# A change to a kernel

A Trainium2 kernel in raw Bass. Each change is traced through the code before it is run; then its result is given, and at the end why.

## The inputs

From the reference program:

~~~python
kernel_name = 'mk_adaln_d1_jaxref_r4_33bfbf'
_drawn_inputs = setup_inputs
def setup_inputs(seed: int=0):
    np.random.seed(seed)
    _w = jnp.asarray
    def _L0_attn_setup():
        import jax, jax.numpy as jnp
        import numpy as np
        EPS = 1.1920929e-07
        def _rms(x):
            return x * jax.lax.rsqrt(jnp.mean(x * x, axis=-1, keepdims=True) + EPS)
        key = jax.random.key(seed)
        k0, k1, k2, k3 = jax.random.split(key, 4)
        B, S, D, DFF = (4, 512, 512, 2048)
        x = jax.random.normal(k0, (B, S, D), dtype=jnp.float32)
        w_qkv = jax.random.normal(k1, (3 * D, D), dtype=jnp.float32) * 0.02
        w_swiglu = jax.random.normal(k2, (2 * DFF, D), dtype=jnp.float32) * 0.02
        w_out = jax.random.normal(k3, (D, DFF), dtype=jnp.float32) * 0.02
        return {'x': x, 'w_qkv': w_qkv, 'w_swiglu': w_swiglu, 'w_out': w_out}
    _L0_attn_in = _L0_attn_setup()
    def _L0_ffn_setup():
        import jax, jax.numpy as jnp
        import numpy as np
        K = 2
        def gelu(v):
            return jax.nn.gelu(v, approximate=False)
        key = jax.random.key(seed)
        ks = jax.random.split(key, 10)
        B, S, D, H, E = (4, 512, 512, 256, 8)
        SH = 2 * H
        u = lambda k_, shape, b: jax.random.uniform(k_, shape, jnp.float32, -b, b)
        return {'x': jax.random.normal(ks[0], (B, S, D), jnp.float32), 'gate_w': u(ks[1], (D, E), 1.0 / D), 'w1': u(ks[2], (E, D, H), 1.0 / D), 'b1': u(ks[3], (E, H), 1.0 / np.sqrt(D)), 'w2': u(ks[4], (E, H, D), 1.0 / H), 'b2': u(ks[5], (E, D), 1.0 / np.sqrt(H)), 'shared_w1': u(ks[6], (D, SH), 1.0 / D), 'shared_b1': u(ks[7], (SH,), 1.0 / np.sqrt(D)), 'shared_w2': u(ks[8], (SH, D), 1.0 / SH), 'shared_b2': u(ks[9], (D,), 1.0 / np.sqrt(SH))}
    _L0_ffn_in = _L0_ffn_setup()
    _L0_c = _w((lambda *s: np.random.randn(*s).astype(np.float32) * 0.05)(2, 512))
    _L0_wmod = _w((lambda *s: np.random.randn(*s).astype(np.float32) * 0.05)(512, 6 * 512) * 512 ** (-0.5))
    _d = {'L0_attn_x': _L0_attn_in['x'], 'L0_attn_w_qkv': _L0_attn_in['w_qkv'], 'L0_attn_w_swiglu': _L0_attn_in['w_swiglu'], 'L0_attn_w_out': _L0_attn_in['w_out'], 'L0_ffn_gate_w': _L0_ffn_in['gate_w'], 'L0_ffn_w1': _L0_ffn_in['w1'], 'L0_ffn_b1': _L0_ffn_in['b1'], 'L0_ffn_w2': _L0_ffn_in['w2'], 'L0_ffn_b2': _L0_ffn_in['b2'], 'L0_ffn_shared_w1': _L0_ffn_in['shared_w1'], 'L0_ffn_shared_b1': _L0_ffn_in['shared_b1'], 'L0_ffn_shared_w2': _L0_ffn_in['shared_w2'], 'L0_ffn_shared_b2': _L0_ffn_in['shared_b2'], 'L0_c': _L0_c, 'L0_wmod': _L0_wmod}
    _x0 = _d['L0_attn_x']
    _d['L0_attn_x'] = jax.random.normal(jax.random.fold_in(jax.random.key(seed), 1), (2, 2048, 512), dtype=_x0.dtype)
    del _x0
    return _d
def setup_inputs(seed=0):
    import zlib
    import numpy as np
    out = dict(_drawn_inputs(seed))
    spreads = {}
    factors = {'L0_attn_w_qkv': 8.0,
     'L0_attn_w_swiglu': 8.0,
     'L0_attn_w_out': 8.0,
     'L0_ffn_gate_w': 170.887,
     'L0_ffn_w1': 200.0,
     'L0_ffn_b1': 200.0,
     'L0_ffn_w2': 187.852,
     'L0_ffn_b2': 200.0,
     'L0_ffn_shared_w1': 200.0,
     'L0_ffn_shared_b1': 200.0,
     'L0_ffn_shared_w2': 200.0,
     'L0_ffn_shared_b2': 200.0}
    for name, (base, spread) in spreads.items():
        noise = np.random.default_rng([zlib.crc32(name.encode()), seed]).standard_normal(out[name].shape)
        drawn = base * np.exp(spread * noise) if base else spread * noise
        out[name] = jnp.asarray(drawn.astype(out[name].dtype))
    for name, factor in factors.items():
        out[name] = (out[name] * factor).astype(out[name].dtype)
    return out
~~~

## The kernel

This version passes the check below. Parts that the changes do not touch are left out, as marked.

~~~python
from collections import namedtuple
from contextlib import ExitStack
import math
import concourse.bass as bass
from concourse import mybir
F32 = mybir.dt.float32
F32R = mybir.dt.float32r
I32 = mybir.dt.int32
U32 = mybir.dt.uint32
ALU = mybir.AluOpType
ACT = mybir.ActivationFunctionType
AX_X = mybir.AxisListType.X
P = 128
TT = 512
LN_EPS = 1e-05
# ... lines 16 to 18 left out
RSQRT_MAGIC = 0x5F3759DF
EXP_LN_SET = "natural_log_exp_and_others"
SILU_SET = "silu_and_others"
GELU_SET = "gelu_and_others"
KB = 1024
# ... lines 24 to 27 left out
def build(nc, x_tok, c, wmod, w_qkv, w_swi, w_sh, w_exp, b1s, b1r, b2p, b2s, gate_w, ident, tri, rank, tokid, ebase,
          thr, jota, steps, dues, jcol_in, list0, zrows, out):
    N, D = x_tok.shape
    NT = N // TT
    NC = D // P
    NB_SEQ = c.shape[1] // NC
    T_SEQ = NT // NB_SEQ
    E = gate_w.shape[1] // NC
    NSUB = TT // P
    NG = N // P
    G_SEQ = NG // NB_SEQ
    H = b1r.shape[1] // E
    HC = H // P
    QKV_W = NC * P
    SWI_W = w_swi.shape[2]
    CHW = NC * TT
    LAST = NT - 1
    NB = w_swi.shape[0] // 2
    NB_S = w_sh.shape[0]
    MOE_W = w_sh.shape[2]
# ... lines 48 to 55 left out
    QKV0, B0, C0, S0, R0 = 0, 4, 12, 20, 24
# ... lines 57 to 67 left out
    with ctx:
        def at(name, kb, shape, dt=F32):
            return nc.alloc_sbuf_tensor_at(name, shape, dt, offset=BASE + int(kb * KB))
        def sem(name):
            return ctx.enter_context(nc.semaphore(name))
        def sems(suffix, names):
            return namedtuple("Sems", names)(*[sem(f"{n}_{suffix}") for n in names.split()])
        w_blk = at("w_blk", 32, [P, NB, 2, SWI_W], F32R)
        w_shr = at("w_shr", 96, [P, NB_S, 2, MOE_W], F32R)
        w_all = at("w_all", 0, [P, E * EXP_W], F32R)
        e_t, W_t, kv_sum, den_t = [[at(f"{n}{i}", 4 * k + 2 * i, [P, D]) for i in range(2)]
                                   for k, n in enumerate(("e_t", "W_t", "kv_sum", "den_t"))]
# ... lines 80 to 86 stand in the diff
        tab_g = at("tab_g", 16, [P, NSLOT, E])
        tab_h = at("tab_h", 18.25, [P, NSLOT, E])
# ... lines 89 to 94 left out
        raw = [at(f"raw{i}", 128 + 6 * i, [P, SWI_W]) for i in range(2)]
# ... lines 96 to 99 left out
        xr = at("xr", 164, [P, 2 * NSUB, D])
        xc_hi = at("xc_hi", 180, [P, 2, D], F32R)
        xc_lo = at("xc_lo", 184, [P, 2, D], F32R)
# ... lines 103 to 109 stand in the diff
        s_t = at("s_t", 176, [P, 2, TT])
        s_hi = at("s_hi", 180, [P, 3, TT], F32R)
        s_lo = at("s_lo", 186, [P, 3, TT], F32R)
        ga_t = [at(f"ga_t{q}", 192 + 2 * q, [P, D]) for q in range(NB_SEQ)]
# ... lines 114 to 138 left out
        def sm(name, shape, dt=F32):
            n = 4
            for s in shape[1:]:
                n *= s
            t = nc.alloc_sbuf_tensor_at(name, shape, dt, offset=BASE + small[0])
            small[0] += (n + 31) // 32 * 32
            assert small[0] <= SIZE
            return t
# ... lines 147 to 150 left out
        due_t = at("due_t", 198.875, [P, 3, NSLOT], I32)
        mean_w = sm("mean_w", [P, P])
        tri_t = sm("tri_t", [P, P])
        ident_t = sm("ident_t", [P, P])
        tab_at = small[0]
        tab = nc.alloc_sbuf_tensor_at("tab", [P, 2, NSLOT], I32, offset=BASE + tab_at)
        c_t = sm("c_t", [P, NC * NB_SEQ])
        c_e = sm("c_e", [P, NC * NB_SEQ])
# ... lines 159 to 164 stand in the diff
        ms_a = sm("ms_a", [P, 2, 2])
        sd_a = sm("sd_a", [P, 2, 2])
        rk_a = sm("rk_a", [P, 2, 2])
        u_a = sm("u_a", [P, 2])
        a_a = sm("a_a", [P, 2])
        y0_a = sm("y0_a", [P, 2])
        b_a = sm("b_a", [P, 2])
        eps_t = sm("eps_t", [P, 3])
        eps_ln, eps_rms, seed_shift = eps_t[:, 0:1], eps_t[:, 1:2], eps_t[:, 2:3]
        gw_t = sm("gw_t", [P, NC * E])
        rank_t = sm("rank_t", [P, E])
# ... lines 176 to 181 left out
        var_t = sm("var_t", [P, NSUB])
        half_t = sm("half_t", [P, NSUB], I32)
        rstd = sm("rstd", [P, NSUB])
        sqv = sm("sqv", [P, NSUB])
# ... lines 186 to 188 left out
        m1, m2, fst, th = [sm(n, [P, NSUB]) for n in ("m1", "m2", "fst", "th")]
        pos_f = sm("pos_f", [P, NT * NSUB, 2])
        pos = sm("pos", [P, NSUB * 2], U32)
        dues_t = at("dues_t", 27, [P, 3, NSLOT])
        jcol = sm("jcol", [P, 1])
        blk_t = sm("blk_t", [P, 1], U32)
        pay = sm("pay", [P, NSUB, 2, 2])
        lg_rows = at("lg_rows", 196, [E, TT])
        nt_e = sm("nt_e", [P, E])
        cum_e = sm("cum_e", [P, E])
        bank = [ctx.enter_context(nc.psum_tensor(f"bank{i}", [P, TT], F32)) for i in range(8)]
# ... lines 200 to 218 stand in the diff
        n2 = sems("norm_2", "h_ok x1_ok tr_ok hT_ok logit_mm rows_ok lt_mm d_ok th_ok mask_ok rk_mm pos_ok gt_ok gt_tr gr_ok "
                         "cnt_mm tab_ok")
        lst_st = sem("lst_st")
        b_in, tb_in, gs_in = sem("b_in"), sem("tb_in"), sem("gs_in")
        b2_ok, g_st = sem("b2_ok"), sem("g_st")
        gi_in, gin_ok = sem("gi_in"), sem("gin_ok")
        lb_in, lb_tr, lb_ok = sem("lb_in"), sem("lb_tr"), sem("lb_ok")
        rw_in = [sem(f"rw_in{i}") for i in range(NR)]
        NA = 2
        sc_st = [sem(f"sc_st{i}") for i in range(NA)]
        settled, sc_go = sem("settled"), sem("sc_go")
        rt = sems("routed", "tr_ok xh_ok xl_ok up u1_ok u_ok gl_ok gt_ok gh_ok gl_lo dn og_ok gr_ok o_ok")
        PASS = {"b": 0, "c": 1, "s": 2}
        def ch(t, m):
            return t[:, m * TT:(m + 1) * TT]
        def rows(t):
            return t[:, :].rearrange("p (c n) -> p c n", c=NC)
# ... lines 236 to 243 stand in the diff
                return w_swi[j], w_blk[:, p, 0, :], w_blk[:, p, 1, :], SWI_W
            if i < R0:
                j = i - S0
                return w_sh[j], w_shr[:, j, 0, :], w_shr[:, j, 1, :], MOE_W
            e, part = (i - R0) // 2, (i - R0) % 2
            n = H if part == 0 else D
# ... lines 250 to 255 stand in the diff
        block = ctx.enter_context(nc.Block())
# ... lines 257 to 267 stand in the diff
                sp.dma_start(wmod_t[k % 3][:, :], wmod[MOD_ORDER[k]]).then_inc(wmod_in[k % 3], 16)
            def store_mod(k):
                sp.wait_ge(mod_row, k - 1)
                sp.dma_start(mod_dram[MOD_ORDER[k]], wmod_t[k % 3][0:NB_SEQ, 0:D]).then_inc(mod_st, 16)
            def store_y(g):
                sp.wait_ge(a.y_ok, g + 1)
                if g > 0:
                    sp.wait_ge(y_st, 16 * g)
                t, n = g // NSUB, g % NSUB
# ... lines 277 to 289 stand in the diff
            sp.wait_ge(gain_ok, NB_SEQ)
            sp.wait_ge(shift_ok, NB_SEQ)
            for q in range(NB_SEQ):
                sp.dma_start(mod_dram[V_CA, q:q + 1, :], gain_a[q][0:1, :]).then_inc(mod_st, 16)
                sp.dma_start(mod_dram[V_SA, q:q + 1, :], shift_a[q][0:1, :]).then_inc(mod_st, 16)
            sp.wait_ge(mod_mm, 4)
            load_wmod(3)
            load_wmod(4)
            for g in range(NG):
                if g + 2 * NSUB < NG:
                    sp.wait_ge(a.tr_ok, g + 1)
                    sp.wait_ge(xa_in, 16 * (2 + g))
                    sp.dma_start(xr[:, g % (2 * NSUB):g % (2 * NSUB) + 1, :],
                                 rows_of(g + 2 * NSUB)).then_inc(xa_in, 16)
# ... lines 304 to 307 left out
                if g == 3:
                    sp.wait_ge(mod_st, 16 * (2 * NB_SEQ + 2))
# ... lines 310 to 312 left out
                if g == 12:
                    sp.dma_start(list_dram, list0).then_inc(pad_st, 16)
                    sp.dma_start(h_dram[N:N + PADS, :], zrows).then_inc(pad_st, 16)
                    for dst, src in ((gw_t, gate_w), (b1s_t, b1s), (rank_t, rank), (tokid_t, tokid), (ebase_t, ebase)):
                        sp.dma_start(dst[:, :], src).then_inc(const_in, 16)
                if g == NG - 4:
                    sp.wait_ge(mod_st, 16 * (2 * NB_SEQ + 4))
                    sp.wait_ge(y_st, 16 * NSUB)
                    sp.dma_start(x_t[:, :], y_dram[0]).then_inc(x_in, 16)
            def load_r(src, t):
                sp.dma_start(r_t[:, :, :], tokens(src, t)).then_inc(r_in, 16)
# ... lines 324 to 430 left out
            for j in range(1, NSLOT):
                for d in range(1, NA):
                    if j >= d:
                        due = sp.value_load(due_t[0:1, d - 1, j:j + 1], min_val=16, max_val=16 * NSLOT)
                        sp.wait_ge(sc_st[(j - d) % NA], due)
                        sp.sem_inc(settled)
                if j >= NA:
                    sp.wait_ge(sc_st[j % NA], 16 * (j // NA))
                sp.sem_inc(sc_go)
            for s, n in ((y_st, 16 * NG), (pad_st, 32), (mod_st, 16 * (2 * NB_SEQ + 4)), (hT_st, 16 * NT), (x1_st, 16 * NT), (r_st, 16 * NT), (g_st, 16 * NT),
# ... lines 441 to 444 left out
        @block.gpsimd
        def _(pool):
# ... lines 447 to 453 stand in the diff
                if i >= R0:
                    src = src.rearrange("p (m n) -> p m n", n=hi.shape[2])
                nc.gpsimd.tensor_scalar(hi, src, 1.0, 1.0, ALU.mult, ALU.mult).then_inc(w_hi_ok, 1)
                pool.wait_ge(w_hi_ok, i + 1)
                nc.gpsimd.tensor_tensor(lo, src, hi.bitcast(F32), ALU.subtract).then_inc(w_ok, 1)
            def fetch(i):
                pool.wait_ge(w_ok, i - 1)
                src, _, _, n = piece_of(i)
                pool.dma_start(raw[i % 2][:, 0:n] if i < S0 else raw_4[i % 2][:, :], src).then_inc(raw_sw[i % 2], 16)
            pool.wait_ge(w_ok, B0)
            for i in range(B0, B0 + 2):
# ... lines 465 to 469 left out
            pool.wait_ge(a.mm, 3 * NG)
# ... lines 471 to 555 left out
        def _(pe):
# ... lines 557 to 570 left out
            def modulate(dst, k, lhs):
                pe.wait_ge(wmod_in[k % 3], 16 * (k // 3 + 1))
                for m in range(NC):
                    ins = nc.tensor.matmul(dst, lhs(m), wmod_t[k % 3][:, m * D:(m + 1) * D], start=(m == 0),
                                           stop=(m == NC - 1))
                ins.then_inc(mod_mm, 1)
            bank_w, bank_e, bank_kv, bank_h = bank[0:4]
            def turn_group(g):
                pe.wait_ge(a.h_ok, g + 1)
                if g > 0:
                    pe.wait_ge(a.lo_ok, g)
                if 3 <= g < 7:
                    pe.wait_ge(mod_row, g - 2)
                for m in range(NC):
                    ins = nc.tensor.transpose(bank_h[:, m * P:(m + 1) * P], xr[:, g % (2 * NSUB), m * P:(m + 1) * P],
                                              ident_t[:, :])
                ins.then_inc(a.tr_ok, 1)
            def project(g, k):
                i = 3 * g + k
                if k == 0:
                    pe.wait_ge(a.lo_ok, g + 1)
                if i >= 4:
                    g4, k4 = (i - 4) // 3, (i - 4) % 3
                    if k4 == 2:
# ... lines 595 to 605 stand in the diff
                ins.then_inc(a.mm, 1)
            def sums(g):
                pe.wait_ge(a.we_ok, 2 * g + 2)
                if g > 0:
                    pe.wait_ge(a.den_ok, g)
                for m in range(NC):
                    at_ = slice(m * P, (m + 1) * P)
                    ins = nc.tensor.matmul(bank_w[:, at_], w_t[g % 2][:, at_], tri_t[:, :], start=True, stop=True)
                ins.then_inc(a.cum, 1)
                for m in range(NC):
                    at_ = slice(m * P, (m + 1) * P)
                    ins = nc.tensor.transpose(bank_e[:, at_], e_t[g % 2][:, at_], ident_t[:, :])
                ins.then_inc(a.cum, 1)
                pe.wait_ge(a.kv_ok, g + 1)
                if g > 0:
                    pe.wait_ge(a.sum_ok, g)
                for m in range(NC):
                    at_ = slice(m * P, (m + 1) * P)
                    ins = nc.tensor.matmul(bank_kv[:, at_], kv_t[g % 2][:, at_], tri_t[:, :], start=True, stop=True)
                ins.then_inc(a.cum, 1)
            def same_rows(q):
                return lambda m: c_b[:, m * NB_SEQ + q, :]
# ... lines 628 to 646 stand in the diff
                if 1 <= g < 5:
                    pe.wait_ge(a.lo_ok, g + 2)
                    modulate(bank_h[0:NB_SEQ, :], g + 1, lambda m: c_t[:, m * NB_SEQ:(m + 1) * NB_SEQ])
            def up2(p, t, s):
                f = ffn[p]
                w = w_blk[:, place(s), :, :]
                if t == 0:
                    pe.wait_ge(w_ok, (B0 if p == "b" else C0) + s + 1)
                first = NC * (NT * PASS[p] + t) if s == 0 else None
                for half in range(2):
# ... lines 657 to 660 left out
                    from_x(bank[4 + o % 3][:, :], w, half * QKV_W, first if half == 0 else None).then_inc(f.up, 1)
            def up1(t, s):
                f = ffn["s"]
                if t == 0:
                    pe.wait_ge(w_ok, S0 + s + 1)
                if s >= 2:
                    pe.wait_ge(f.act_ok, NB_S * t + s - 1)
                from_x(bank[4 + s % 2][:, :], w_shr[:, s, :, :], 0, NC * (NT * PASS["s"] + t) if s == 0 else None).then_inc(f.up, 1)
            def down(p, t, s, w, col, nb):
# ... lines 670 to 672 left out
                for g in range(NSUB):
                    if s == 0:
# ... lines 675 to 678 left out
                        elif g == 0:
                            pe.wait_ge(a.den_ok, NG)
# ... lines 681 to 780 left out
            def slot_down(j, at_e):
# ... lines 782 to 786 left out
                for m in range(HC):
                    tok = slice(m * P, (m + 1) * P)
                    hi = w_all[:, bass.ds(at_e + 2 * MOE_W + m * 2 * D, D)]
                    lo = w_all[:, bass.ds(at_e + 2 * MOE_W + m * 2 * D + D, D)]
# ... lines 791 to 841 left out
            for j in range(NSLOT):
# ... lines 843 to 848 left out
                slot_down(j, at_e[j])
                if j + 3 < NSLOT:
# ... lines 851 to 858 stand in the diff
                n_chain[0] += 1
                ins.then_inc(act_chain, 1)
                act.wait_ge(act_chain, n_chain[0])
            def split(ready, count):
# ... lines 863 to 875 stand in the diff
                    act.wait_ge(a.mm, 3 * (g - 1))
                nc.scalar.activation(xc_hi[:, g % 2, :], bank[3][:, :], ACT.Copy).then_inc(a.hi_ok, 1)
            def square_h(g):
                act.wait_ge(a.h_ok, g + 1)
# ... lines 880 to 885 stand in the diff
                act.wait_ge(a.ms_ok, 2 * g + k)
                nc.scalar.activation(junk[1][:, :], bank[4 + i % 4][:, :], ACT.Square,
                                     accum_out=ms_a[:, g % 2, k:k + 1]).then_inc(a.ms_ok, 1)
            def seed(g):
                act.wait_ge(a.ms_ok, 2 * g + 2)
                act.wait_ge(a.r_ok, g // NSUB + 1)
                then(nc.scalar.activation(sd_a[:, g % 2, :], ms_a[:, g % 2, :], ACT.Ln, bias=eps_rms,
                                          scale=r2_a[:, g // NSUB % 2, g % NSUB:g % NSUB + 1]))
                nc.scalar.activation(sd_a[:, g % 2, :], sd_a[:, g % 2, :], ACT.Exp, scale=-0.5).then_inc(a.seed_ok, 1)
            def exponential(g, k, dst):
                i = 3 * g + k
                act.wait_ge(a.rk_ok, g + 1)
                if g >= 2:
                    act.wait_ge(a.cum, 3 * (g - 2) + k + 1)
                    act.wait_ge(a.kv_ok, g - 1)
                nc.scalar.activation(dst[g % 2][:, :], bank[4 + i % 4][:, :], ACT.Exp,
                                     scale=rk_a[:, g % 2, k:k + 1]).then_inc(a.we_ok, 1)
            def sum_kv(g):
                act.wait_ge(a.cum, 3 * (g + 1))
                act.wait_ge(a.sum_ok, g)
                if g >= 2:
                    act.wait_ge(a.y_ok, g - 1)
                if g % G_SEQ == 0:
                    ins = nc.scalar.activation(kv_sum[g % 2][:, :], bank[2][:, :], ACT.Copy)
                else:
                    for m in range(NC):
                        at_ = slice(m * P, (m + 1) * P)
                        ins = nc.scalar.activation(kv_sum[g % 2][:, at_], bank[2][:, at_], ACT.Identity,
                                                   bias=kv_sum[(g - 1) % 2][:, (m + 1) * P - 1:(m + 1) * P])
                ins.then_inc(a.sum_ok, 1)
            def reciprocal(g):
                act.wait_ge(a.den_ok, g + 1)
                act.wait_ge(a.y_ok, g)
                then(nc.scalar.activation(rec_t[:, :], den_t[g % 2][:, :], ACT.Ln, scale=SEED_SCALE))
                nc.scalar.activation(rec_t[:, :], rec_t[:, :], ACT.Exp, scale=-1.0,
                                     bias=seed_shift).then_inc(a.rec_ok, 1)
# ... lines 922 to 948 stand in the diff
                if 1 <= g < 5:
                    take_row(g + 1)
                if g == NG - 2:
                    split(x_in, 16)
            def block_bc(p, t, s):
                f = ffn[p]
                act.wait_ge(f.up, 2 * (NB * t + s) + 1)
                nc.scalar.activation(act_t[:, s % 2, :], bank[4 + 2 * s % 3][:, :], ACT.Silu).then_inc(f.act_ok, 1)
                act.wait_ge(f.s_ok, NB * t + s + 1)
                nc.scalar.activation(s_hi[:, s % 3, :], s_t[:, s % 2, :], ACT.Copy).then_inc(f.sh_ok, 1)
            def block_s(t, s):
# ... lines 960 to 963 left out
                nc.scalar.activation(s_t[:, s % 2, :], bank[4 + s % 2][:, :], ACT.Gelu,
                                     bias=b1s_t[:, s:s + 1]).then_inc(f.act_ok, 1)
# ... lines 966 to 968 left out
                nc.scalar.activation(s_hi[:, (NB_S * t + s) % 3, :], s_t[:, s % 2, :], ACT.Copy).then_inc(f.sh_ok, 1)
            def take_hT(u, g):
                act.wait_ge(n2.tr_ok, NSUB * u + g + 1)
# ... lines 972 to 974 left out
                nc.scalar.activation(rows(hT)[:, :, g * P:(g + 1) * P],
                                     norm_bank(u)[:, :].rearrange("p (m n) -> p m n", m=NC), ACT.Copy).then_inc(n2.hT_ok, 1)
            def take_logits(u):
                act.wait_ge(n2.logit_mm, u + 1)
                nc.scalar.activation(lg_rows[:, :], norm_bank(u)[0:E, :], ACT.Copy).then_inc(n2.rows_ok, 1)
# ... lines 980 to 1058 left out
            def slot_o(j):
# ... lines 1060 to 1062 left out
                nc.scalar.activation(p_t[j % 2][:, :], bank_o[j % 2][:, :], ACT.Copy,
                                     scale=gate_t[:, j:j + 1]).then_inc(rt.og_ok, 1)
# ... lines 1065 to 1080 left out
        def _(dve):
# ... lines 1082 to 1086 left out
            def then(ins):
                n_chain[0] += 1
                ins.then_inc(dve_chain, 1)
                dve.wait_ge(dve_chain, n_chain[0])
            dve.wait_ge(c_exp, 1)
            then(nc.vector.tensor_scalar(c_e[:, :], c_e[:, :], 1.0, None, ALU.add))
            then(nc.vector.reciprocal(c_e[:, :], c_e[:, :]))
            nc.vector.tensor_tensor(c_t[:, :], c_t[:, :], c_e[:, :], ALU.mult).then_inc(c_silu, 1)
# ... lines 1095 to 1146 stand in the diff
            def columns_lo(g):
                dve.wait_ge(a.hi_ok, g + 1)
                nc.vector.tensor_tensor(xc_lo[:, g % 2, :], bank[3][:, :], xc_hi[:, g % 2, :].bitcast(F32),
                                        ALU.subtract).then_inc(a.lo_ok, 1)
            def scales(g):
                t, n = g // NSUB, g % NSUB
                dve.wait_ge(a.r_ok, t + 1)
                dve.wait_ge(a.ms_ok, 2 * g + 2)
                then(nc.vector.tensor_scalar(u_a[:, :], ms_a[:, g % 2, :], r2_a[:, t % 2, n:n + 1], RMS_EPS, ALU.mult,
                                             ALU.add))
                dve.wait_ge(a.seed_ok, g + 1)
                sd = sd_a[:, g % 2, :]
                then(nc.vector.tensor_tensor(a_a[:, :], sd, sd, ALU.mult))
                then(nc.vector.tensor_tensor(y0_a[:, :], sd, r_pair[:, t % 2, n, :], ALU.mult))
                then(nc.vector.scalar_tensor_tensor(out=b_a[:, :], in0=a_a[:, :], scalar=-0.5, in1=u_a[:, :], op0=ALU.mult,
                                                    op1=ALU.mult))
                nc.vector.scalar_tensor_tensor(out=rk_a[:, g % 2, :], in0=b_a[:, :], scalar=1.5, in1=y0_a[:, :],
                                               op0=ALU.add, op1=ALU.mult).then_inc(a.rk_ok, 1)
            def k_times_v(g):
                t, n = g // NSUB, g % NSUB
                dve.wait_ge(a.mm, 3 * g + 3)
                dve.wait_ge(a.we_ok, 2 * g + 1)
                if g >= 2:
                    dve.wait_ge(a.cum, 3 * (g - 1))
                nc.vector.scalar_tensor_tensor(out=kv_t[g % 2][:, :], in0=bank[4 + (3 * g + 2) % 4][:, :],
                                               scalar=r_pair[:, t % 2, n, 0:1], in1=w_t[g % 2][:, :], op0=ALU.mult,
                                               op1=ALU.mult).then_inc(a.kv_ok, 1)
            def in_chunks(t):
                return t[:, :].rearrange("p (c n) -> p c n", c=NC)
            def denominator(g):
                dve.wait_ge(a.cum, 3 * g + 1)
                dve.wait_ge(a.den_ok, g)
                if g % G_SEQ == 0:
                    then(nc.vector.tensor_scalar(W_t[g % 2][:, :], bank[0][:, :], W_EPS, None, ALU.add))
                else:
                    sum_before = in_chunks(W_t[(g - 1) % 2])[:, :, P - 1:P].broadcast_to([P, NC, P])
                    then(nc.vector.tensor_tensor(in_chunks(W_t[g % 2]), in_chunks(bank[0]), sum_before, ALU.add))
                dve.wait_ge(a.cum, 3 * g + 2)
                nc.vector.scalar_tensor_tensor(out=den_t[g % 2][:, :], in0=bank[1][:, :], scalar=1.0, in1=W_t[g % 2][:, :],
                                               op0=ALU.add, op1=ALU.mult).then_inc(a.den_ok, 1)
            def quotient(g):
                dve.wait_ge(a.rec_ok, g + 1)
                dve.wait_ge(a.sum_ok, g + 1)
                if g >= 3:
                    dve.wait_ge(y_st, 16 * (g - 2))
                y = y_t[g % 3][:, :]
                n_chain[0] += 1
                nc.vector.tensor_tensor(den_t[g % 2][:, :], den_t[g % 2][:, :], rec_t[:, :], ALU.mult).then_inc(dve_chain, 1)
# ... lines 1195 to 1230 stand in the diff
                        if t + 1 < NT:
                            for m in range(2):
                                ins = statistics(NSUB * (t + 1) + m)
                            then(ins)
                        roots(t)
# ... lines 1236 to 1243 stand in the diff
                f = ffn[p]
                dve.wait_ge(f.up, 2 * (NB * t + s) + 2)
                dve.wait_ge(f.act_ok, NB * t + s + 1)
                nc.vector.tensor_tensor(s_t[:, s % 2, :], act_t[:, s % 2, :], bank[4 + (2 * s + 1) % 3][:, :],
                                        ALU.mult).then_inc(f.s_ok, 1)
                dve.wait_ge(f.sh_ok, NB * t + s + 1)
                nc.vector.tensor_tensor(s_lo[:, s % 3, :], s_t[:, s % 2, :], s_hi[:, s % 3, :].bitcast(F32),
                                        ALU.subtract).then_inc(f.sl_ok, 1)
# ... lines 1252 to 1566 left out
def kernel(**inputs):
# ... lines 1568 to 1571 left out
    B, S, D = x.shape
    nc_, n = D // P, B * S
    E, _, H = inputs["L0_ffn_w1"].shape
# ... lines 1575 to 1578 left out
    w_qkv = np.asarray(inputs["L0_attn_w_qkv"]).T
    w_qkv = np.concatenate([w_qkv[:, D:2 * D], w_qkv[:, 0:D], w_qkv[:, 2 * D:]], axis=1).reshape(nc_, P, 3 * D)
# ... lines 1581 to 1594 left out
    first = [32 * KB // 4 + e * 4096 for e in range(4)] + [0, 4096] + [96 * KB // 4, 112 * KB // 4]
# ... lines 1596 to 1631 left out
~~~

## The check

Each version is built for the chip and then run in the instruction-level simulator with its race detector on. The run must end, and the outputs must be finite and agree with the reference within bounds. A version can fail by a data race, a semaphore race, a deadlock, NaN or inf, wrong values, a read of memory that it has not written, or a refusal by the build. The simulator fills memory that was never written with NaN and refuses most reads of bytes that still belong to an earlier tile.

## Change 1, to the kernel above

~~~diff
--- before.py
+++ after.py
@@ -80,7 +80,7 @@
         rec_t = at("rec_t", 16, [P, D])
         y_t = [at(f"y_t{i}", 18 + 2 * i, [P, D]) for i in range(3)]
         w_t, kv_t = [[at(f"{n}{i}", 24 + 4 * k + 2 * i, [P, D]) for i in range(2)] for k, n in enumerate(("w_t", "kv_t"))]
-        c_b = at("c_b", 0, [P, NC * NB_SEQ, P])
+        c_b = at("c_b", 32, [P, NC * NB_SEQ, P])
         hT = at("hT", 0, [P, CHW])
         hrow = at("hrow", 8, [P, NSUB, D])
         cb1, sbb, gbb, gb_t = [at(n, 24 + 2 * i, [P, D]) for i, n in enumerate(("cb1", "sbb", "gbb", "gb_t"))]
@@ -103,7 +103,7 @@
         gain_a = [at(f"gain_a{q}", 188 + 4 * q, [P, D]) for q in range(NB_SEQ)]
         shift_a = [at(f"shift_a{q}", 190 + 4 * q, [P, D]) for q in range(NB_SEQ)]
         junk = [at(f"junk{i}", 200 + 2 * i, [P, D]) for i in range(2)]
-        raw_q = [raw[0], raw[1]] + [at(f"raw_q{i}", 92 + 6 * i, [P, SWI_W]) for i in range(2)]
+        raw_q = at("raw_q", 92, [P, NC, SWI_W])
         wmod_t = [at(f"wmod_t{i}", k, [P, CHW]) for i, k in enumerate((148, 156, 140))]
         r_t = at("r_t", 164, [P, NSUB, D])
         act_t = at("act_t", 172, [P, 2, TT])
@@ -159,6 +159,8 @@
         stat_a = sm("stat_a", [P, 2, NSUB, 6])
         mv_a = sm("mv_a", [P, 2, NSUB, 2])
         rs_a = sm("rs_a", [P, 2, NSUB])
+        va_a = sm("va_a", [P, 2, NSUB])
+        sv_a = sm("sv_a", [P, 2, NSUB])
         ss_a = sm("ss_a", [P, 2, NSUB])
         r_pair = sm("r_pair", [P, 2, NSUB, 2])
         r2_a = sm("r2_a", [P, 2, NSUB])
@@ -200,19 +202,21 @@
         b_qk, b_x = bank[6], bank[7]
         const_in, c_in, turn_in = sem("const_in"), sem("c_in"), sem("turn_in")
         wmod_in = [sem(f"wmod_in{v}") for v in range(3)]
-        raw_in = [sem(f"raw_in{i}") for i in range(4)]
+        raw_in = [sem(f"raw_in{i}") for i in range(2)]
+        part_in = [sem(f"part_in{k}") for k in range(3)]
+        part_hi, part_ok = sem("part_hi"), sem("part_ok")
         raw_sw = [sem("raw_sw0"), sem("raw_sw1")]
         w_hi_ok, w_ok = sem("w_hi_ok"), sem("w_ok")
         set_ok = sem("set_ok")
         c_exp, c_silu = sem("c_exp"), sem("c_silu")
         mod_mm, mod_row, gain_ok, shift_ok = [sem(n) for n in ("mod_mm", "mod_row", "gain_ok", "shift_ok")]
         mod_st = sem("mod_st")
-        xa_in, x_in, r_in = sem("xa_in"), sem("x_in"), sem("r_in")
+        x0_in, xa_in, x_in, r_in = sem("x0_in"), sem("xa_in"), sem("x_in"), sem("r_in")
         r_st, x1_st, out_st = sem("r_st"), sem("x1_st"), sem("out_st")
         xh_ok, xl_ok = sem("xh_ok"), sem("xl_ok")
         y_st, hT_st, pad_st = sem("y_st"), sem("hT_st"), sem("pad_st")
         hr_st = sem("hr_st")
-        a = sems("first", "h_ok sq_ok r_ok tr_ok hi_ok lo_ok mm ms_ok seed_ok rk_ok we_ok kv_ok cum den_ok sum_ok rec_ok y_ok")
+        a = sems("first", "h_ok va_ok sv_ok sq_ok ss_ok r_ok tr_ok hi_ok lo_ok mm ms_ok seed_ok rk_ok we_ok kv_ok cum den_ok sum_ok rec_ok y_ok")
         act_chain, pool_chain, dve_chain = sem("act_chain"), sem("pool_chain"), sem("dve_chain")
         ffn = {p: sems(p, "up act_ok s_ok sh_ok sl_ok dn ev_ok") for p in "bcs"}
         bc_in, r0_ok = sem("bc_in"), sem("r0_ok")
@@ -236,8 +240,6 @@
         def tokens(dram, t):
             return dram[t * TT:(t + 1) * TT, :].rearrange("(g p) d -> p g d", p=P)
         def piece_of(i):
-            if i < B0:
-                return w_qkv[i], w_blk[:, 1 + i, 0, :], w_blk[:, 1 + i, 1, :], SWI_W
             if i < S0:
                 j = i - B0
                 p = place(j % NB)
@@ -250,6 +252,10 @@
             at_ = E_PLACE[e] * KB // 4 + part * 2 * MOE_W
             both = w_all[:, at_:at_ + 2 * MOE_W].rearrange("p (m k n) -> p m k n", k=2, n=n)
             return w_exp[e, part], both[:, :, 0, :], both[:, :, 1, :], MOE_W
+        def part_of(h):
+            k, two = h // 2, slice(h % 2 * 2, h % 2 * 2 + 2)
+            cols = slice(k * D, (k + 1) * D)
+            return raw_q[:, two, cols], w_blk[:, 1 + two.start:1 + two.stop, 0, cols], w_blk[:, 1 + two.start:1 + two.stop, 1, cols]
         SP_PIECES = 8
         def norm_bank(u):
             return b_x if u < LAST else bank[6]
@@ -257,11 +263,12 @@
         @block.sync
         def _(sp):
             def piece(i):
-                if i >= B0:
-                    sp.wait_ge(w_ok, max(i - 1, B0))
+                sp.wait_ge(w_ok, max(i - 1, B0))
                 src, _, _, n = piece_of(i)
-                place_ = raw_q[i] if i < B0 else raw[i % 2]
-                sp.dma_start(place_[:, 0:n], src).then_inc(raw_in[i if i < B0 else i % 2], 16)
+                sp.dma_start(raw[i % 2][:, 0:n], src).then_inc(raw_in[i % 2], 16)
+            def load_part(k):
+                sp.dma_start(raw_q[:, :, k * D:(k + 1) * D],
+                             w_qkv.rearrange("m p n -> p m n")[:, :, k * D:(k + 1) * D]).then_inc(part_in[k], 16)
             def rows_of(g, n=1):
                 return x_tok[g * P:(g + n) * P, :].rearrange("(g p) d -> p g d", p=P)
             def load_wmod(k):
@@ -277,13 +284,15 @@
                 dst = y_dram[t].rearrange("p (c n) -> p c n", c=NC)[:, :, n * P:(n + 1) * P]
                 sp.dma_start(dst, y_t[g % 3][:, :].rearrange("p (c n) -> p c n", c=NC)).then_inc(y_st, 16)
             sp.dma_start(c_t[:, :], c).then_inc(c_in, 16)
-            sp.dma_start(xr[:, 0:NSUB, :], rows_of(0, NSUB)).then_inc(xa_in, 16)
             load_wmod(0)
             load_wmod(1)
+            sp.dma_start(xr[:, 0:1, :], rows_of(0)).then_inc(x0_in, 16)
             for dst, src in ((ident_t, ident), (tri_t, tri)):
                 sp.dma_start(dst[:, :], src).then_inc(turn_in, 16)
-            for i in range(B0):
-                piece(i)
+            load_part(0)
+            sp.dma_start(xr[:, 1:NSUB, :], rows_of(1, NSUB - 1)).then_inc(xa_in, 16)
+            load_part(1)
+            load_part(2)
             load_wmod(2)
             sp.wait_ge(xa_in, 16)
             sp.dma_start(xr[:, NSUB:2 * NSUB, :], rows_of(NSUB, NSUB)).then_inc(xa_in, 16)
@@ -447,7 +456,7 @@
             def split_piece(i):
                 _, hi, lo, n = piece_of(i)
                 if i < SP_PIECES:
-                    pool.wait_ge(raw_in[i % 2], 16 * (i // 2))
+                    pool.wait_ge(raw_in[i % 2], 16 * (i // 2 - 1))
                 else:
                     pool.wait_ge(raw_sw[i % 2], 16 * ((i - SP_PIECES) // 2 + 1))
                 src = raw[i % 2][:, 0:n] if i < S0 else raw_4[i % 2][:, :]
@@ -595,11 +604,9 @@
                         pe.wait_ge(a.kv_ok, g4 + 1)
                     else:
                         pe.wait_ge(a.we_ok, 2 * g4 + k4 + 1)
-                if i == 3:
-                    pe.wait_ge(shift_ok, NB_SEQ)
                 for m in range(NC):
-                    if i == 0:
-                        pe.wait_ge(w_ok, m + 1)
+                    if g == 0 and m % 2 == 0:
+                        pe.wait_ge(part_ok, 2 * k + m // 2 + 1)
                     tok = slice(m * P, (m + 1) * P)
                     ins = by_tokens(bank[4 + i % 4][:, :], xc_hi[:, g % 2, tok], xc_lo[:, g % 2, tok],
                                     w_blk[:, 1 + m, :, :], k * D, m == 0, m == NC - 1)
@@ -628,19 +635,24 @@
             pe.wait_ge(c_silu, 2)
             modulate(bank[0][:, :], 0, same_rows(0))
             modulate(bank[1][:, :], 1, same_rows(0))
-            modulate(bank[2][:, :], 0, same_rows(1))
             pe.wait_ge(turn_in, 32)
             turn_group(0)
-            modulate(bank[7][:, :], 1, same_rows(1))
             for g in range(NG):
                 project(g, 0)
+                if g == 1:
+                    pe.wait_ge(gain_ok, 1)
+                    modulate(bank[0][:, :], 1, same_rows(1))
                 if 0 < g and g + 1 < NG:
                     turn_group(g + 1)
                 project(g, 1)
                 if g == 0:
+                    modulate(bank[2][:, :], 0, same_rows(1))
+                    project(g, 2)
                     turn_group(1)
+                    continue
                 if g == 1:
                     pe.wait_ge(gain_ok, NB_SEQ)
+                    pe.wait_ge(shift_ok, NB_SEQ)
                 if g >= 1:
                     sums(g - 1)
                 project(g, 2)
@@ -851,8 +863,8 @@
                     at_e.append(expert(j + 3))
         @block.scalar
         def _(act):
+            nc.scalar.preload_act_table_set(EXP_LN_SET)
             act.wait_ge(c_in, 16)
-            nc.scalar.preload_act_table_set(EXP_LN_SET)
             nc.scalar.activation(c_e[:, :], c_t[:, :], ACT.Exp, scale=-1.0).then_inc(c_exp, 1)
             n_chain = [0]
             def then(ins):
@@ -863,13 +875,16 @@
                 act.wait_ge(ready, count)
                 for m in range(NC):
                     nc.scalar.activation(ch(x_hi, m), ch(x_t, m), ACT.Copy).then_inc(xh_ok, 1)
-            def weights_hi(i):
-                act.wait_ge(raw_in[i], 16)
-                _, hi, _, n = piece_of(i)
-                nc.scalar.activation(hi, raw_q[i][:, 0:n], ACT.Copy).then_inc(w_hi_ok, 1)
+            def weights_hi(h):
+                raw_, hi, _ = part_of(h)
+                act.wait_ge(part_in[h // 2], 16)
+                ins = nc.scalar.activation(hi, raw_, ACT.Copy).then_inc(part_hi, 1)
+                if h == 5:
+                    act.wait_ge(part_hi, 6)
+                    act.sem_inc(w_hi_ok, B0)
             def take_shift(q):
                 act.wait_ge(mod_mm, 2 * (q + 1))
-                nc.scalar.activation(shift_a[q][:, :], bank[1 if q == 0 else 7][:, :], ACT.Copy).then_inc(shift_ok, 1)
+                nc.scalar.activation(shift_a[q][:, :], bank[1 if q == 0 else 0][:, :], ACT.Copy).then_inc(shift_ok, 1)
             def columns_hi(g):
                 act.wait_ge(a.tr_ok, g + 1)
                 if g >= 2:
@@ -880,6 +895,15 @@
                 act.wait_ge(a.sq_ok, g)
                 nc.scalar.activation(junk[0][:, :], xr[:, g % (2 * NSUB), :], ACT.Square,
                                      accum_out=ss_a[:, g // NSUB % 2, g % NSUB:g % NSUB + 1]).then_inc(a.sq_ok, 1)
+            def seed_spread(t, first=0, end=NSUB):
+                act.wait_ge(a.va_ok, t + 1 if (t, first) == (0, 0) else t + 2)
+                then(nc.scalar.activation(sv_a[:, 0, first:end], va_a[:, t % 2, first:end], ACT.Ln))
+                nc.scalar.activation(sv_a[:, 0, first:end], sv_a[:, 0, first:end], ACT.Exp, scale=-0.5).then_inc(a.sv_ok, 1)
+            def seed_root(t):
+                act.wait_ge(a.sq_ok, NSUB * (t + 1))
+                act.wait_ge(a.r_ok, t)
+                then(nc.scalar.activation(sv_a[:, 1, :], ss_a[:, t % 2, :], ACT.Ln, bias=eps_rms, scale=1.0 / D))
+                nc.scalar.activation(sv_a[:, 1, :], sv_a[:, 1, :], ACT.Exp, scale=-0.5).then_inc(a.ss_ok, 1)
             def square(g, k):
                 i = 3 * g + k
                 act.wait_ge(a.mm, i + 1)
@@ -922,27 +946,41 @@
             def take_row(k):
                 act.wait_ge(mod_mm, k + 3)
                 nc.scalar.activation(wmod_t[k % 3][0:NB_SEQ, 0:D], bank[3][0:NB_SEQ, :], ACT.Copy).then_inc(mod_row, 1)
+            seed_spread(0, 0, 1)
             weights_hi(0)
-            take_shift(0)
             weights_hi(1)
             columns_hi(0)
+            take_shift(0)
             weights_hi(2)
             weights_hi(3)
-            take_shift(1)
-            for g in range(NSUB):
-                square_h(g)
+            seed_spread(0, 1, NSUB)
+            weights_hi(4)
+            weights_hi(5)
+            square_h(0)
             for g in range(NG):
                 square(g, 0)
                 if g + 1 < NG:
                     columns_hi(g + 1)
+                if g == 0:
+                    for n in range(1, NSUB):
+                        square_h(n)
+                    seed_root(0)
+                if g == 1:
+                    take_shift(1)
                 t, n = g // NSUB + 1, g % NSUB
+                if t < NT and n == 0 and g > 0:
+                    seed_spread(t)
                 if t < NT and n in (1, 2):
                     square_h(NSUB * t + 2 * n - 2)
                     square_h(NSUB * t + 2 * n - 1)
+                    if n == 2:
+                        seed_root(t)
                 square(g, 1)
                 seed(g)
                 exponential(g, 0, w_t)
                 exponential(g, 1, e_t)
+                if g == 0:
+                    seed_spread(1)
                 if g >= 1:
                     sum_kv(g - 1)
                     reciprocal(g - 1)
@@ -1095,52 +1133,65 @@
             dve.wait_ge(c_silu, 1)
             nc.vector.tensor_copy(c_b[:, :, :], c_t[:, :].rearrange("p (k o) -> p k o", o=1).broadcast_to(
                 [P, NC * NB_SEQ, P])).then_inc(c_silu, 1)
-            def rsqrt(dst, var, half, tmp_):
-                then(nc.vector.tensor_scalar(half, var.bitcast(I32), 1, None, ALU.logical_shift_right))
-                then(nc.vector.tensor_scalar(dst.bitcast(I32), half, -1.0, float(RSQRT_MAGIC), ALU.mult, ALU.add))
-                for _ in range(3):
-                    then(nc.vector.tensor_tensor(tmp_, dst, dst, ALU.mult))
-                    then(nc.vector.scalar_tensor_tensor(out=tmp_, in0=tmp_, scalar=-0.5, in1=var, op0=ALU.mult,
-                                                        op1=ALU.mult))
-                    then(nc.vector.scalar_tensor_tensor(out=dst, in0=tmp_, scalar=1.5, in1=dst, op0=ALU.add,
-                                                        op1=ALU.mult))
             def split(g):
                 for m in range(NC):
                     dve.wait_ge(xh_ok, g + m + 1)
                     nc.vector.tensor_tensor(ch(x_lo, m), ch(x_t, m), ch(x_hi, m).bitcast(F32),
                                             ALU.subtract).then_inc(xl_ok, 1)
-            def weights_lo(i):
-                dve.wait_ge(w_hi_ok, i + 1)
-                _, hi, lo, n = piece_of(i)
-                nc.vector.tensor_tensor(lo, raw_q[i][:, 0:n], hi.bitcast(F32), ALU.subtract).then_inc(w_ok, 1)
+            def weights_lo(h):
+                raw_, hi, lo = part_of(h)
+                dve.wait_ge(part_hi, h + 1)
+                nc.vector.tensor_tensor(lo, raw_, hi.bitcast(F32), ALU.subtract).then_inc(part_ok, 1)
+                if h == 5:
+                    dve.wait_ge(part_ok, 6)
+                    dve.sem_inc(w_ok, B0)
             def take_gain(q):
                 dve.wait_ge(mod_mm, 1 + 2 * q)
                 nc.vector.tensor_scalar(gain_a[q][:, :], bank[2 * q][:, :], 1.0, None, ALU.add).then_inc(gain_ok, 1)
             def statistics(g):
-                dve.wait_ge(xa_in, 16 * (1 if g < NSUB else 2 if g < 2 * NSUB else g - 2 * NSUB + 3))
+                if g == 0:
+                    dve.wait_ge(x0_in, 16)
+                else:
+                    dve.wait_ge(xa_in, 16 * (1 if g < NSUB else 2 if g < 2 * NSUB else g - 2 * NSUB + 3))
                 return nc.vector.bn_stats(stat_a[:, g // NSUB % 2, g % NSUB, :], xr[:, g % (2 * NSUB), :])
-            def deviations(t):
-                for n in range(NSUB):
+            def deviations(t, first=0, end=NSUB):
+                for n in range(first, end):
                     ins = nc.vector.bn_aggr(mv_a[:, t % 2, n, :], stat_a[:, t % 2, n, :])
                 then(ins)
-                then(nc.vector.tensor_scalar(var_t[:, :], mv_a[:, t % 2, :, 1], LN_EPS, None, ALU.add))
-                rsqrt(rs_a[:, t % 2, :], var_t[:, :], half_t[:, :], sqv[:, :])
+                nc.vector.tensor_scalar(va_a[:, t % 2, first:end], mv_a[:, t % 2, first:end, 1], LN_EPS, None,
+                                        ALU.add).then_inc(a.va_ok, 1)
+            def one_step(dst, seed_, of):
+                step = sqv[:, 0:dst.shape[1]]
+                then(nc.vector.tensor_tensor(step, seed_, seed_, ALU.mult))
+                then(nc.vector.scalar_tensor_tensor(out=step, in0=step, scalar=-0.5, in1=of, op0=ALU.mult, op1=ALU.mult))
+                then(nc.vector.scalar_tensor_tensor(out=dst, in0=step, scalar=1.5, in1=seed_, op0=ALU.add, op1=ALU.mult))
+            def spread(t, first=0, end=NSUB):
+                dve.wait_ge(a.sv_ok, t + 1 if (t, first) == (0, 0) else t + 2)
+                dve.wait_ge(a.va_ok, t + 1 if (t, first) == (0, 0) else t + 2)
+                one_step(rs_a[:, t % 2, first:end], sv_a[:, 0, first:end], va_a[:, t % 2, first:end])
             def norm(g):
                 t, n = g // NSUB, g % NSUB
                 q = t // T_SEQ
                 row = xr[:, g % (2 * NSUB), :]
                 dve.wait_ge(gain_ok, q + 1)
-                dve.wait_ge(shift_ok, q + 1)
                 then(nc.vector.scalar_tensor_tensor(out=row, in0=row, scalar=mv_a[:, t % 2, n, 0:1], in1=gain_a[q][:, :],
                                                     op0=ALU.subtract, op1=ALU.mult))
-                nc.vector.scalar_tensor_tensor(out=row, in0=row, scalar=rs_a[:, t % 2, n:n + 1], in1=shift_a[q][:, :],
+                if g > 0:
+                    dve.wait_ge(shift_ok, q + 1)
+                    shift(g)
+            def shift(g):
+                t, n = g // NSUB, g % NSUB
+                row = xr[:, g % (2 * NSUB), :]
+                by = shift_a[t // T_SEQ] if g > 0 else bank[1]
+                nc.vector.scalar_tensor_tensor(out=row, in0=row, scalar=rs_a[:, t % 2, n:n + 1], in1=by[:, :],
                                                op0=ALU.mult, op1=ALU.add).then_inc(a.h_ok, 1)
             def roots(t):
                 dve.wait_ge(a.sq_ok, NSUB * (t + 1))
                 pair = r_pair[:, t % 2, :, :]
                 then(nc.vector.tensor_scalar(var_t[:, :], ss_a[:, t % 2, :], 1.0 / D, RMS_EPS, ALU.mult, ALU.add))
-                rsqrt(rstd[:, :], var_t[:, :], half_t[:, :], sqv[:, :])
-                then(nc.vector.tensor_copy(pair[:, :, 0], rstd[:, :]))
+                dve.wait_ge(a.ss_ok, t + 1)
+                one_step(rstd[:, :], sv_a[:, 1, :], var_t[:, :])
+                nc.vector.tensor_copy(pair[:, :, 0], rstd[:, :])
                 then(nc.vector.tensor_scalar(pair[:, :, 1], rstd[:, :], -1.0, None, ALU.mult))
                 nc.vector.scalar_tensor_tensor(out=r2_a[:, t % 2, :], in0=rstd[:, :], scalar=1.0 / D, in1=rstd[:, :],
                                                op0=ALU.mult, op1=ALU.mult).then_inc(a.r_ok, 1)
@@ -1195,36 +1246,52 @@
                 then(nc.vector.tensor_tensor(y, kv_sum[g % 2][:, :], rec_t[:, :], ALU.mult))
                 nc.vector.scalar_tensor_tensor(out=y, in0=den_t[g % 2][:, :], scalar=2.0, in1=y, op0=ALU.subtract,
                                                op1=ALU.mult, reverse0=True).then_inc(a.y_ok, 1)
-            for g in range(NSUB):
-                ins = statistics(g)
-            then(ins)
-            deviations(0)
-            weights_lo(0)
+            then(statistics(0))
+            deviations(0, 0, 1)
+            spread(0, 0, 1)
             take_gain(0)
             norm(0)
+            weights_lo(0)
+            dve.wait_ge(mod_mm, 2)
+            shift(0)
             weights_lo(1)
             columns_lo(0)
             weights_lo(2)
             weights_lo(3)
             for g in range(1, NSUB):
-                norm(g)
+                ins = statistics(g)
+            then(ins)
+            deviations(0, 1, NSUB)
+            weights_lo(4)
+            weights_lo(5)
+            spread(0, 1, NSUB)
+            norm(1)
+            columns_lo(1)
+            norm(2)
+            norm(3)
             roots(0)
+            scales(0)
+            for m in range(NSUB):
+                ins = statistics(NSUB + m)
+            then(ins)
+            deviations(1)
             take_gain(1)
-            for g in range(NG):
+            for g in range(1, NG):
                 t, n = g // NSUB + 1, g % NSUB
-                if g >= 1:
-                    k_times_v(g - 1)
+                k_times_v(g - 1)
                 if g >= 2:
                     quotient(g - 2)
                 if g == NG - 1:
                     split(0)
                 if t < NT:
                     if n == 0:
-                        for m in range(0 if g == 0 else 2, NSUB):
+                        for m in range(2, NSUB):
                             ins = statistics(NSUB * t + m)
                         then(ins)
                         deviations(t)
                     elif n < 3:
+                        if n == 1:
+                            spread(t)
                         norm(NSUB * t + 2 * n - 2)
                         norm(NSUB * t + 2 * n - 1)
                     else:
@@ -1236,8 +1303,7 @@
                 if g + 1 < NG:
                     columns_lo(g + 1)
                 scales(g)
-                if g >= 1:
-                    denominator(g - 1)
+                denominator(g - 1)
             k_times_v(NG - 1)
             quotient(NG - 2)
             def block_bc(p, t, s):
~~~

### Trace

1. The hunks in order.
- `c_b` moves from 0 KB to 32 KB.
- `raw_q` becomes one 24 KB tile at 92.
- `va_a` and `sv_a` are added to the small area.
- Semaphores: `raw_in` goes from 4 to 2; `part_in`, `part_hi`, `part_ok`, `x0_in`, `a.va_ok`, `a.sv_ok`, `a.ss_ok` are new.
- `piece_of` loses the QKV case and `part_of` is new.
- SP loads row group 0 alone and weights in column thirds.
- Pool waits `raw_in` at `16 * (i // 2 - 1)`.
- PE waits `part_ok`, moves sequence 1's modulation to banks 2 and 0, and runs `project(0, 2)` before `turn_group(1)`.
- ACT preloads earlier, splits halves of thirds, and adds `seed_spread` and `seed_root`.
- DVE drops `rsqrt`, uses one Newton step, shifts group 0 from bank 1, and peels trip 0.

2. Space. `raw_q` is 4*1536*4 = 24 KB, 92 to 116, which is `w_blk` slots 5 and 6 (12 KB each from 32). QKV results use slots 1 to 4, 44 to 92, so source and results are disjoint. `c_b` is 8*128*4 = 4 KB, 32 to 36, in slot 0. The small area grows by 64 bytes; its total cannot be formed. `tab` at `tab_at` overlays these attention statistics; with NSLOT = 71 it is 568 bytes and now ends earlier in the list, so it reaches nothing new that lives longer.

3. Does Pool overwrite `c_b` in slot 0 while PE still reads it? The last read is `modulate(bank[0][:, :], 1, same_rows(1))` at g = 1. `split_piece(4)` waits for `raw_in[0]` at 16. SP's printed prologue issues no `piece`, and passes `sp.wait_ge(shift_ok, NB_SEQ)` before its loop. `shift_ok` 2 comes from `take_shift(1)`, which waits for `mod_mm` 4, the completion of that modulate. Closed by `shift_ok`. For `raw_q`, Pool waits `w_ok` >= 4, given only after `part_ok` 6.

4. Counts on the shared weight semaphores. ACT adds 4 to `w_hi_ok` after `part_hi` 6; DVE adds 4 to `w_ok` after `part_ok` 6. Could Pool's `w_hi_ok` >= 5 be met by other increments? Only 4 + 1 exist then, so both are needed. ACT's increment precedes `take_shift(1)` in its program, hence precedes the `raw_in` path too. Pieces 4, 5, 6, 7 wait for 16, 16, 32, 32 on alternate semaphores, which each receive two DMAs; piece 6 waits `w_ok` 5. These agree.

5. Part indices. `part_of(h)`: h = 0 gives column third 0, slots 1 and 2; h = 5 gives third 2, slots 3 and 4. PE waits `2 * k + m // 2 + 1`: k = 0, m = 0 gives 1; k = 0, m = 2 gives 2; k = 2, m = 2 gives 6. The reads are `1 + m` at `k * D`. They match. Each third has its own `part_in`, so no DMA increments mix.

6. The start by hand. DVE does `statistics(0)` after `x0_in`, then `va_ok` = 1. ACT `seed_spread(0, 0, 1)` gives `sv_ok` = 1. DVE spreads, takes gain (`mod_mm` 1) and does the first half of `norm(0)`. `weights_lo(0)` needs `part_hi` 1, from ACT's next instruction. `shift(0)` waits `mod_mm` 2 and gives `h_ok` 1. PE `turn_group(0)` then lets `columns_hi(0)` run, and `weights_lo(1)`, `columns_lo(0)` follow. No cycle.

7. Do ACT and DVE collide on bank 1? The Trainium skill's PSUM page says that even two reads of one bank and quadrant by different engines collide. `take_shift(0)` stands after `columns_hi(0)`, which waits `tr_ok` 1; PE's transpose waits `h_ok` 1, which `shift(0)` increments at completion. Ordered. `shift(0)` has one PSUM tensor input and one SBUF, which is legal.

8. The rest of group 0. DVE: statistics 1 to 3, `va_ok` 2, then `weights_lo(4)`. ACT: `weights_hi(3)`, `seed_spread(0, 1, NSUB)` waits `va_ok` 2, `weights_hi(4)`. DVE's increment comes before its wait for `part_hi` 5. PE's `project(0, 2)` needs `part_ok` 6 and nothing from `norm(1)`. Then `norm(1)` gives `h_ok` 2, PE turns group 1, ACT `columns_hi(1)`, DVE `columns_lo(1)`, `norm(2)`, `norm(3)`; ACT squares 1 to 3 and `seed_root(0)` gives `ss_ok` 1; `roots(0)` gives `r_ok` 1. ACT then squares Q, seeds, and `scales(0)` gives `rk_ok` 1.

9. Trip 1. ACT ends trip 0 with `seed_spread(1)`, waiting `va_ok` 3 from `deviations(1)`, which stands before the DVE loop and needs `xa_in` 32 only. DVE's `spread(1)` waits `sv_ok` 3. PE: `project(1, 0)`, `gain_ok` 1, bank 0 modulate, `turn_group(2)`. ACT: `columns_hi(2)`, `take_shift(1)` from bank 0. `take_gain(1)` from bank 2 stands before the DVE loop with `mod_mm` 3, given at g = 0. `sums(0)` rewrites banks 0, 1, 2 only after `gain_ok` 2 and `shift_ok` 2. The removed `i == 3` wait guarded bank 7, which no modulate writes now.

10. Does SP overwrite `xr` slot 0 before `square_h(0)` has read it? Its loop starts after `shift_ok` 2, which follows `square_h(0)` to `square_h(3)` on ACT's strict FIFO. `load_wmod(3)` waits `mod_mm` 4, after both last reads of `wmod_t[0]` and `[1]`. Closed.

11. A middle trip, g = 4, t = 2. ACT waits `va_ok` 4. DVE before it needs `we_ok` 7, `rec_ok` 3 and `xa_in` 96, from trip 3 of ACT and the SP load at g = 3. The unseen SP tails are unchanged; `scales(4)` already stood behind the same DVE statistics. `sv_a[:, 0]` is rewritten after `deviations(2)`, which follows DVE's `spread(1)`. `sv_a[:, 1]` is guarded by `act.wait_ge(a.r_ok, t)`. At the last trips `t < NT` stops both sides together.

12. Same-engine reads. In `roots` the plain `tensor_copy` is followed by a `then` instruction on the FIFO engine, whose completion is waited. `one_step` chains every instruction. `va_a` is read in `spread` after `va_ok`. `eps_rms` is now read in `seed_root(0)`, after `h_ok` 4 rather than `r_ok` 1; its writer is left out, but the DVE's early lines are the likely place and either wait would cover it there.

13. Numbers. The seed is `Exp(-0.5 * Ln(v))`, both in the natural-log and exp set, with table error far below 1e-3; one Newton step squares it. The values are var + eps and mean square + eps, both positive.

14. `rsqrt` is deleted from the DVE block. Whether left-out DVE code still calls it cannot be seen; no printed line does, though `half_t` and `RSQRT_MAGIC` remain. The verdict does not rest on this.

15. Weighing. No printed line shows a fault. The riskiest new access is `c_b` in slot 0, read as late as g = 1; it is closed by `sp.wait_ge(shift_ok, NB_SEQ)` ahead of every piece load. The remaining doubt is the unseen use of `rsqrt` and the small area's bound. The forecast is a pass.

Verdict before the run: it passes the check (chance of passing: 82 in 100).

### Result

The version passed the check. It also gave the right result on a Trainium2 chip.

## Why change 1 passed

A near version failed with a data race:

~~~text
RaceCondition: Single-core race (core 0)
WRITE(e_t0_52) without proper synchronization with prior op READ(c_b_68) which is PE instruction #69, but this WRITE is only synchronized with PE instructions through #56.
Prior Instruction I-2823 :  PE Matmult wait:S[wmod_in1]>=16 out=[dt.float32@bank0_set:[[512, 128], [1, 512]]] in=[dt.float32@wmod_t1_101_set:[[2048, 128], [1, 512]], dt.float32@c_b_68_set+128:[[1024, 128], [1, 128]]] start_tensor_calc=True stop_tensor_calc=False tile_size=(128, 128) tile_position=(0, 0) 
[cut]
~~~

From that version to this one:

~~~diff
--- before.py
+++ after.py
@@ -81,5 +81,5 @@
         y_t = [at(f"y_t{i}", 18 + 2 * i, [P, D]) for i in range(3)]
         w_t, kv_t = [[at(f"{n}{i}", 24 + 4 * k + 2 * i, [P, D]) for i in range(2)] for k, n in enumerate(("w_t", "kv_t"))]
-        c_b = at("c_b", 0, [P, NC * NB_SEQ, P])
+        c_b = at("c_b", 32, [P, NC * NB_SEQ, P])
         hT = at("hT", 0, [P, CHW])
         hrow = at("hrow", 8, [P, NSUB, D])
@@ -966,5 +966,5 @@
                         square_h(n)
                     seed_root(0)
-                if g == 2:
+                if g == 1:
                     take_shift(1)
                 t, n = g // NSUB + 1, g % NSUB
~~~

`c_b` now lives late. Its last read is `modulate(bank[0][:, :], 1, same_rows(1))`, which PE issues at g = 1 after `project(1, 0)`. At 32 KB it fills 32 to 36, the start of `w_blk`, clear of the attention tiles ending at 32 (`w_t`, `kv_t` take 24 to 32).

The near version has `c_b = at("c_b", 0, ...)`, bytes 0 to 4 KB, the same as `e_t0` (0 to 2) and `e_t1` (2 to 4). ACT's trip 0 runs `exponential(g, 1, e_t)`, whose waits cover `a.rk_ok`. That reaches PE's group 0 work and `turn_group(1)`, since DVE runs `columns_lo(1)` before `scales(0)`, but neither `project(1, 0)` nor the g = 1 modulate behind it. The message names that pair: WRITE(e_t0_52) against READ(c_b_68) by PE #69, ordered only through #56. The instruction waits on `wmod_in1`, which gives k = 1, writes bank0 and reads `c_b` at +128, which gives q = 1, m = 0.

The second differing line does not touch this pair. With `take_shift(1)` at g = 2, ACT's `sum_kv(0)` in trip 1 would wait for `sums(0)`, which PE issues only after `shift_ok` 2, which ACT would give only in trip 2. By the code that is a deadlock of its own; the message does not report it.

At the new place the next printed writers are the weight pieces. SP's printed prologue calls no `piece`, and its loop follows `sp.wait_ge(shift_ok, NB_SEQ)`; the second `shift_ok` needs `mod_mm` 4, the completion of that modulate. Pool also waits on `raw_in`. The deciding rule, that a write must be ordered after earlier reads of the same bytes, comes from the message; the addresses come from the code.

The trace in hindsight. The forecast was right. Step 3 decided it: it named the g = 1 modulate as the last `c_b` read and closed it with `shift_ok` and `mod_mm` 4. It did not compare the old address with `e_t`, which is where the near version raced. Step 12 guessed at the writer of `eps_rms` ("the likely place"), and step 14 left open whether unseen code calls `rsqrt`; the result settles both for the build and the simulator, as it does the small-area bound of step 2. Step 13's seed error was an estimate; the result and the chip run bear it out for these inputs. Step 3 also rests on left-out `piece` calls lying after the printed prologue.

To carry over. When a change moves the last read of a setup tile later into the main loop, list every tile that shares its bytes and check that each first write waits on something after that read.
